# A change to a kernel

A Trainium2 kernel in Tile. Each change is traced through the code before it is run; then its result is given, and at the end why.

## The inputs

From the reference program:

~~~python
kernel_name = 'mk_sandwich_d1_jaxref_r8_31ab17'
~~~

The reference program's inputs, by name, type and shape:

~~~text
L0_attn_x: float32 [8, 256, 256]
L0_attn_w_qkv: float32 [3072, 256]
L0_attn_w_o: float32 [256, 2048]
L0_attn_qn_g: float32 [128]
L0_attn_qn_b: float32 [128]
L0_attn_kn_g: float32 [128]
L0_attn_kn_b: float32 [128]
L0_ffn_gate_w: float32 [8, 256]
L0_ffn_w_gate: float32 [8, 256, 176]
L0_ffn_w_up: float32 [8, 256, 176]
L0_ffn_w_down: float32 [8, 176, 256]
L0_ffn_shgate_w: float32 [256]
L0_ffn_shw_gate: float32 [256, 352]
L0_ffn_shw_up: float32 [256, 352]
L0_ffn_shw_down: float32 [352, 256]
~~~

## The kernel

This version passes the check below.

~~~python
import math
from contextlib import ExitStack
import concourse.bass as bass
import concourse.tile as tile
from concourse import mybir
from concourse.masks import make_identity
from concourse._compat import with_exitstack
F32 = mybir.dt.float32
U32 = mybir.dt.uint32
I32 = mybir.dt.int32
BF16 = mybir.dt.bfloat16
AX = mybir.AxisListType
AF = mybir.ActivationFunctionType
ALU = mybir.AluOpType
PSUM = bass.MemoryType.PSUM
DRAM = bass.MemoryType.DRAM
P = 128
B, S, HID = 8, 256, 256
H, HKV, D = 16, 4, 128
REP = H // HKV
NT = S // P
NTILES = B * NT
KC = HID // P
ROPE_BASE = 1000000.0
EPS = 1e-5
E, TOPK, HE, HS = 8, 2, 176, 352
NSH = -(-HS // P)
NR = E + 1
TB = 256
EH = E * HE + HS
T = B * S
NB = T * TOPK // P + E - 1
LB = 4
NEG = -1.0e30
@with_exitstack
def block_kernel(
    ctx: ExitStack,
    tc: tile.TileContext,
    x,
    wqkvT,
    woT,
    qn_g,
    qn_b,
    kn_g,
    kn_b,
    gwT,
    wg,
    wu,
    wd,
    cos,
    ssin,
    sel,
    out,
):
    nc = tc.nc
    scale = 1.0 / math.sqrt(D)
    HD = D // 2
    const = ctx.enter_context(tc.tile_pool(name="const", bufs=1))
    wpool = ctx.enter_context(tc.tile_pool(name="wpool", bufs=1))
    dram = ctx.enter_context(tc.tile_pool(name="dram", bufs=1, space=DRAM))
    q4pool = ctx.enter_context(tc.tile_pool(name="q4pool", bufs=5))
    small = ctx.enter_context(tc.tile_pool(name="small", bufs=6))
    x_all = const.tile([P, NTILES, HID], F32, name="x_all")
    xfT = const.tile([P, KC, NTILES * P], F32, name="xfT")
    chosen = const.tile([P, NTILES, TOPK, E], F32, name="chosen")
    place = const.tile([P, NTILES, TOPK], F32, name="place")
    share = const.tile([P, NTILES, TOPK + 1], F32, name="share")
    wo_sb = wpool.tile([P, H, HID], F32, tag="wo", name="wo_sb")
    gw_sb = const.tile([P, KC, NR], F32, name="gw_sb")
    sgu_sb = const.tile([P, KC, 2, HS], F32, name="sgu_sb")
    sd_sb = const.tile([P, NSH, HID], F32, name="sd_sb")
    xf_rows = dram.tile([T, HID], F32, name="xf_rows")
    ys = dram.tile([NB * P, HID], F32, name="ys")
    member = const.tile([P, P], F32, name="member")
    cg = {s: const.tile([P, NT, D], F32, name=f"cg_{s}") for s in "qk"}
    sg = {s: const.tile([P, NT, D], F32, name=f"sg_{s}") for s in "qk"}
    bb = {s: const.tile([P, NT, D], F32, name=f"bb_{s}") for s in "qk"}
    def load_x(b):
        nc.sync.dma_start(
            out=x_all[:, b * NT : (b + 1) * NT, :],
            in_=x[b].rearrange("(t p) d -> p t d", p=P),
        )
    w_all = wpool.tile([P, 6, KC, 512], F32, tag="w", name="w_qkv")
    def load_w(g):
        nc.sync.dma_start(
            out=w_all[:, g],
            in_=wqkvT[:, g * 512 : (g + 1) * 512].rearrange("(c p) o -> p c o", p=P),
        )
        return w_all[:, g]
    groups = [4, 5, 0, 1, 2, 3]
    load_x(0)
    w_qkv = {4: load_w(4)}
    sh = ctx.enter_context(tc.tile_pool(name="sh", bufs=2))
    scratch = sh.tile([P, NSH * TB // D, D], F32, tag="hT", name="scratch")
    cos_sb, sin_sb = scratch[:, 0:NT], scratch[:, NT : 2 * NT]
    gb = {}
    for s, ga, ba in (("k", kn_g, kn_b), ("q", qn_g, qn_b)):
        for n, a in (("g", ga), ("b", ba)):
            gb[s, n] = sh.tile([P, 1, D], F32, tag=f"{n}_{s}", name=f"{n}_{s}", bufs=1)
            nc.sync.dma_start(out=gb[s, n][:, 0, :], in_=a.partition_broadcast(P))
        if s == "k":
            nc.sync.dma_start(out=cos_sb, in_=cos.rearrange("(t p) d -> p t d", p=P))
            nc.sync.dma_start(out=sin_sb, in_=ssin.rearrange("(t p) d -> p t d", p=P))
    for g in groups[1:]:
        w_qkv[g] = load_w(g)
        if g == 0:
            load_x(1)
    for b in range(2, B):
        load_x(b)
    nc.sync.dma_start(out=wo_sb, in_=woT.rearrange("(h p) o -> p h o", p=P))
    nc.sync.dma_start(out=gw_sb, in_=gwT.rearrange("(c p) e -> p c e", p=P))
    for j, w in enumerate((wg, wu)):
        nc.sync.dma_start(
            out=sgu_sb[:, :, j, :], in_=w[:, E * HE :].rearrange("(c p) h -> p c h", p=P)
        )
    nc.sync.dma_start(
        out=sd_sb[:, : HS // P, :],
        in_=wd[E * HE : E * HE + HS // P * P, :].rearrange("(c p) d -> p c d", p=P),
    )
    nc.sync.dma_start(out=sd_sb[: HS % P, HS // P, :], in_=wd[E * HE + HS // P * P :, :])
    ident = const.tile([P, P], F32, name="ident")
    make_identity(nc, ident)
    nhalf = const.tile([P, REP], F32, name="nhalf")
    nc.gpsimd.memset(nhalf, -0.5)
    identb = const.tile([P, P], BF16, name="identb")
    mask = const.tile([P, REP, P], BF16, name="mask")
    nc.gpsimd.memset(mask, 0.0)
    nc.gpsimd.affine_select(
        out=mask,
        in_=mask,
        compare_op=ALU.is_ge,
        fill=NEG,
        base=0,
        pattern=[[0, REP], [-1, P]],
        channel_multiplier=1,
    )
    iota_e = const.tile([P, E], F32, name="iota_e")
    nc.gpsimd.iota(
        iota_e, pattern=[[1, E]], base=0, channel_multiplier=0,
        allow_small_or_imprecise_dtypes=True,
    )
    before = const.tile([P, P], BF16, name="before")
    nc.gpsimd.memset(before, 1.0)
    nc.gpsimd.affine_select(
        out=before, in_=before, compare_op=ALU.is_gt, fill=0.0, base=0,
        pattern=[[1, P]], channel_multiplier=-1,
    )
    ones = const.tile([P, P], BF16, name="ones")
    nc.gpsimd.memset(ones, 1.0)
    count = const.tile([P, E], BF16, name="count")
    nc.gpsimd.memset(count, 0.0)
    first = const.tile([P, E], F32, name="first")
    nc.gpsimd.iota(
        first, pattern=[[T, E]], base=0, channel_multiplier=0,
        allow_small_or_imprecise_dtypes=True,
    )
    number = const.tile([P, NTILES], F32, name="number")
    nc.gpsimd.iota(
        number, pattern=[[P, NTILES]], base=0, channel_multiplier=1,
        allow_small_or_imprecise_dtypes=True,
    )
    nc.gpsimd.memset(member, 0.0)
    iota_p = const.tile([P, P], F32, name="iota_p")
    nc.gpsimd.iota(
        iota_p, pattern=[[1, P]], base=0, channel_multiplier=0,
        allow_small_or_imprecise_dtypes=True,
    )
    sqs = []
    for j in range(2):
        sq = const.tile([P, REP, D + 4], F32, name=f"sq_{j}")
        nc.gpsimd.memset(sq[:, :, D : D + 1], EPS)
        sqs.append(sq)
    def tables(s):
        g_b = gb[s, "g"].to_broadcast([P, NT, D])
        o_b = gb[s, "b"].to_broadcast([P, NT, D])
        so = sh.tile([P, NT, D], F32, tag="sl", name=f"so_{s}")
        nc.vector.tensor_mul(cg[s], cos_sb, g_b)
        nc.vector.tensor_mul(bb[s], cos_sb, o_b)
        for lo, hi in ((0, HD), (HD, 0)):
            a, z = slice(lo, lo + HD), slice(hi, hi + HD)
            nc.vector.tensor_mul(sg[s][:, :, a], sin_sb[:, :, a], g_b[:, :, z])
            nc.vector.tensor_mul(so[:, :, a], sin_sb[:, :, a], o_b[:, :, z])
        nc.vector.tensor_add(bb[s], bb[s], so)
        if s == "q":
            for tab in (cg[s], sg[s], bb[s]):
                nc.vector.tensor_scalar_mul(tab, tab, scale)
    def centre(g):
        heads = w_qkv[g].rearrange("p c (h d) -> p (c h) d", d=D)
        wm = small.tile([P, KC * REP], F32, tag="wm", name=f"wm_{g}")
        nc.vector.tensor_reduce(out=wm, in_=heads, axis=AX.X, op=ALU.add)
        nc.vector.tensor_scalar_mul(wm, wm, 1.0 / D)
        nc.vector.tensor_tensor(
            out=heads, in0=heads,
            in1=wm[:, :, None].to_broadcast([P, KC * REP, D]), op=ALU.subtract,
        )
    stats = {}
    def norm_stats(src, name):
        st = small.tile([P, 6], F32, tag="st", name=f"st_{name}")
        mv = small.tile([P, 2], F32, tag="mv", name=f"mv_{name}")
        nc.vector.bn_stats(st, src)
        nc.vector.bn_aggr(mv, st)
        rstd = small.tile([P, 1], F32, tag="rstd", name=f"rstd_{name}")
        nc.vector.tensor_scalar_add(mv[:, 1:2], mv[:, 1:2], EPS)
        nc.gpsimd.tensor_tensor(rstd, mv[:, 1:2], nhalf[:, 0:1], ALU.pow)
        stats[name] = mv[:, 0:1], rstd
    def norm_apply(dst, src, name):
        mean, rstd = stats.pop(name)
        nc.vector.tensor_scalar(dst, src, mean, rstd, ALU.subtract, ALU.mult)
    ps_mm = ctx.enter_context(tc.tile_pool(name="ps_mm", bufs=2, space=PSUM))
    ps_tr = ctx.enter_context(tc.tile_pool(name="ps_tr", bufs=2, space=PSUM))
    ps_sc = ctx.enter_context(tc.tile_pool(name="ps_sc", bufs=2, space=PSUM))
    ps_av = ctx.enter_context(tc.tile_pool(name="ps_av", bufs=1, space=PSUM))
    ps_o = ctx.enter_context(tc.tile_pool(name="ps_o", bufs=1, space=PSUM))
    shared = {}
    def hidden_units(tb, hT, c):
        m = min(P, HS - c * P)
        ts = slice(tb * TB, (tb + 1) * TB)
        pg = ps_mm.tile([P, TB], F32, tag="mm", name=f"g_{tb}_{c}")
        pool, tag = ((ps_av, "av"), (ps_o, "o"))[(tb * NSH + c) % 2]
        pu = pool.tile([P, TB], F32, tag=tag, name=f"u_{tb}_{c}")
        for j, ps in enumerate((pg, pu)):
            for k in range(KC):
                nc.tensor.matmul(
                    ps[:m, :],
                    lhsT=sgu_sb[:, k, j, c * P : c * P + m],
                    rhs=xfT[:, k, ts],
                    start=(k == 0),
                    stop=(k == KC - 1),
                )
        sl = sh.tile([P, TB], F32, tag="sl", name=f"sl_{tb}_{c}")
        nc.scalar.activation(sl[:m, :], pg[:m, :], AF.Silu)
        nc.vector.tensor_mul(hT[:m, c, :], sl[:m, :], pu[:m, :])
    def leave(tb, hT, j):
        i = tb * (TB // P) + j
        ps = ps_sc.tile([P, HID], F32, tag="sc", name=f"sd_{i}")
        for c in range(NSH):
            m = min(P, HS - c * P)
            nc.tensor.matmul(
                ps,
                lhsT=hT[:m, c, j * P : (j + 1) * P],
                rhs=sd_sb[:m, c, :],
                start=(c == 0),
                stop=(c == NSH - 1),
            )
        nc.scalar.activation(
            shared[i // 4][:, i % 4, :], ps, AF.Copy, scale=share[:, i, TOPK : TOPK + 1]
        )
    def shared_steps():
        steps = []
        hT = {}
        def begin(tb):
            hT[tb] = sh.tile([P, NSH, TB], F32, tag="hT", name=f"hT_{tb}")
            if tb % 2 == 0:
                shared[tb // 2] = q4pool.tile([P, 4, HID], F32, tag="q4", name="q4")
        for tb in range(T // TB + 1):
            for c in range(NSH):
                if tb < T // TB:
                    if c == 0:
                        steps.append(lambda tb=tb: (begin(tb), hidden_units(tb, hT[tb], 0)))
                    else:
                        steps.append(lambda tb=tb, c=c: hidden_units(tb, hT[tb], c))
                if c < TB // P and tb > 0:
                    steps.append(lambda tb=tb - 1, j=c: leave(tb, hT[tb], j))
        return steps
    todo = shared_steps()
    def fill(n):
        for f in todo[:n]:
            f()
        del todo[:n]
    with ExitStack() as actx:
        akv = actx.enter_context(tc.tile_pool(name="akv", bufs=2))
        aot = actx.enter_context(tc.tile_pool(name="aot", bufs=12))
        xw = actx.enter_context(tc.tile_pool(name="xw", bufs=2))
        rw = actx.enter_context(tc.tile_pool(name="rw", bufs=3))
        sw = actx.enter_context(tc.tile_pool(name="sw", bufs=3))
        projections = [(g, t) for g in groups for t in range(NT)]
        units = [(g, t, r) for g in range(HKV) for t, r in ((0, 0), (1, 0), (1, 2))]
        NS = len(units)
        assert NS == len(projections)
        seqs = [{"xnT": {}, "qT": {}, "oT": {}} for _ in range(B)]
        now = {}
        def prepare(b, t):
            i = b * NT + t
            norm_stats(x_all[:, i, :], f"x_{i}")
        def prepared(b, t):
            i = b * NT + t
            xn = xw.tile([P, HID], F32, tag="xn", name=f"xn_{i}")
            norm_apply(xn, x_all[:, i, :], f"x_{i}")
            now["xn", i] = xn
        def turn_x(b, t):
            i = b * NT + t
            xn = now.pop(("xn", i))
            tr = ps_tr.tile([P, KC, P], F32, tag="tr", name=f"tx_{i}")
            for c in range(KC):
                nc.tensor.transpose(tr[:, c, :], xn[:, c * P : (c + 1) * P], ident)
            xnT = xw.tile([P, KC, P], F32, tag="xnT", name=f"xnT_{i}", bufs=4)
            nc.vector.tensor_copy(xnT, tr)
            seqs[b]["xnT"][t] = xnT
        def multiply(b, j):
            g, t = projections[j]
            ps = ps_mm.tile([P, REP, D], F32, tag="mm", name=f"qkv_{b}_{j}")
            for c in range(KC):
                nc.tensor.matmul(
                    ps.rearrange("p h d -> p (h d)"),
                    lhsT=seqs[b]["xnT"][t][:, c, :],
                    rhs=w_qkv[g][:, c, :],
                    start=(c == 0),
                    stop=(c == KC - 1),
                )
            now["mm", b, j] = ps
        def square(b, j):
            g, t = projections[j]
            ps = now["mm", b, j]
            if g == 5:
                if t == 0:
                    seqs[b]["v"] = akv.tile([P, NT, HKV * D], F32, tag="v", name=f"v_{b}")
                nc.scalar.copy(seqs[b]["v"][:, t, :], ps.rearrange("p h d -> p (h d)"))
                return
            now["sq", b, j] = sqs[(b * NS + j) % len(sqs)]
            nc.scalar.activation(now["sq", b, j][:, :, :D], ps, AF.Square, scale=D**-0.5)
        def deviation(b, j):
            if projections[j][0] == 5:
                return
            ve = small.tile([P, REP], F32, tag="ves", name=f"ves_{b}_{j}")
            nc.vector.tensor_reduce(
                out=ve, in_=now.pop(("sq", b, j))[:, :, : D + 1], axis=AX.X, op=ALU.add
            )
            now["ve", b, j] = ve
        def power(b, j):
            if projections[j][0] == 5:
                return
            rstd = small.tile([P, REP], F32, tag="rstds", name=f"rstds_{b}_{j}")
            nc.gpsimd.tensor_tensor(rstd, now.pop(("ve", b, j)), nhalf, ALU.pow)
            now["rstd", b, j] = rstd
        def normalise(b, j):
            if projections[j][0] == 5:
                return
            ps, rstd = now.pop(("mm", b, j)), now.pop(("rstd", b, j))
            qn = rw.tile([P, REP, D], F32, tag="qn", name=f"qn_{b}_{j}", bufs=2)
            for h in range(REP):
                nc.scalar.activation(
                    qn[:, h, :], ps[:, h, :], AF.Copy, scale=rstd[:, h : h + 1]
                )
            now["qn", b, j] = qn
        def which(j):
            g, t = projections[j]
            return "k" if g == 4 else "q", t
        def rope_cos(b, j):
            if projections[j][0] == 5:
                return
            s, t = which(j)
            t1 = rw.tile([P, REP, D], F32, tag="t1", name=f"t1_{b}_{j}")
            nc.vector.tensor_mul(
                t1, now["qn", b, j], cg[s][:, t : t + 1, :].to_broadcast([P, REP, D])
            )
            now["t1", b, j] = t1
        def rope_sin(b, j):
            if projections[j][0] == 5:
                return
            s, t = which(j)
            qn = now.pop(("qn", b, j))
            t2 = rw.tile([P, REP, D], F32, tag="t2", name=f"t2_{b}_{j}", bufs=2)
            for lo, hi in ((0, HD), (HD, 0)):
                nc.gpsimd.tensor_tensor(
                    t2[:, :, lo : lo + HD],
                    qn[:, :, hi : hi + HD],
                    sg[s][:, t : t + 1, lo : lo + HD].to_broadcast([P, REP, HD]),
                    ALU.mult,
                )
            now["t2", b, j] = t2
        def rope_offset(b, j):
            if projections[j][0] == 5:
                return
            s, t = which(j)
            t2 = now["t2", b, j]
            nc.gpsimd.tensor_tensor(
                t2, t2, bb[s][:, t : t + 1, :].to_broadcast([P, REP, D]), ALU.add
            )
        def rope_sum(b, j):
            if projections[j][0] == 5:
                return
            t1 = now["t1", b, j]
            nc.vector.tensor_add(t1, t1, now.pop(("t2", b, j)))
        def turn_heads(b, j):
            g, t = projections[j]
            if g == 5:
                return
            if t == 0:
                if g == 4:
                    seqs[b]["kT"] = akv.tile([P, HKV, S], F32, tag="kT", name=f"kT_{b}")
                else:
                    seqs[b]["qT"][g] = q4pool.tile([P, REP, S], F32, tag="q4", name="q4")
            dst = seqs[b]["kT"] if g == 4 else seqs[b]["qT"][g]
            tr = ps_tr.tile([P, REP, P], F32, tag="tr", name=f"tq_{b}_{j}")
            t1 = now.pop(("t1", b, j))
            for h in range(REP):
                nc.tensor.transpose(tr[:, h, :], t1[:, h, :], ident)
            nc.scalar.copy(dst[:, :, t * P : (t + 1) * P], tr)
        def shape(u):
            return (REP, P) if units[u][1] == 0 else (2, 2 * P)
        def score(b, u):
            g, t, r0 = units[u]
            nh, w = shape(u)
            sc = ps_sc.tile([P, nh, w], F32, tag="sc", name=f"sc_{b}_{u}")
            def product(h, k, **flags):
                nc.tensor.matmul(
                    sc[:, h, k * P : (k + 1) * P],
                    lhsT=seqs[b]["qT"][g][:, r0 + h, t * P : (t + 1) * P],
                    rhs=seqs[b]["kT"][:, g, k * P : (k + 1) * P],
                    **flags,
                )
            if t == 1:
                for h in range(nh):
                    product(h, 0, start=True, stop=True)
            nc.tensor.matmul(
                sc[:, :, w - P :], lhsT=identb, rhs=mask[:, :nh, :], start=True, stop=False
            )
            for h in range(nh):
                product(h, t, start=False, stop=(h == nh - 1))
            now["sc", b, u] = sc
        def maximum(b, u):
            nh, w = shape(u)
            nm = small.tile([P, nh], F32, tag="nmx", name=f"nmx_{b}_{u}")
            nc.vector.tensor_reduce(
                out=nm, in_=now["sc", b, u], axis=AX.X, op=ALU.max, negate=True
            )
            now["nm", b, u] = nm
        def exponential(b, u):
            nh, w = shape(u)
            sc, nm = now.pop(("sc", b, u)), now.pop(("nm", b, u))
            ex = sw.tile([P, nh, w], F32, tag="ex", name=f"ex_{b}_{u}")
            rs = small.tile([P, nh], F32, tag="rs", name=f"rs_{b}_{u}")
            for h in range(nh):
                nc.scalar.activation(
                    ex[:, h, :], sc[:, h, :], AF.Exp,
                    bias=nm[:, h : h + 1], accum_out=rs[:, h : h + 1],
                )
            now["ex", b, u], now["rs", b, u] = ex, rs
        def inverse(b, u):
            rr = small.tile([P, shape(u)[0]], F32, tag="rr", name=f"rr_{b}_{u}")
            nc.vector.reciprocal(rr, now.pop(("rs", b, u)))
            now["rr", b, u] = rr
        def weights(b, u):
            nh, w = shape(u)
            ex, rr = now["ex", b, u], now.pop(("rr", b, u))
            if nh == REP:
                nc.gpsimd.tensor_tensor(
                    ex, ex, rr[:, :, None].to_broadcast([P, nh, w]), ALU.mult
                )
            else:
                for h in range(nh):
                    nc.scalar.activation(
                        ex[:, h, :], ex[:, h, :], AF.Copy, scale=rr[:, h : h + 1]
                    )
        def turn_weights(b, u):
            t = units[u][1]
            ex = now.pop(("ex", b, u))
            tr = ps_tr.tile([P, 4, P], F32, tag="tr", name=f"tp_{b}_{u}")
            for c in range(4):
                h, k = (c, 0) if t == 0 else (c % 2, c // 2)
                nc.tensor.transpose(tr[:, c, :], ex[:, h, k * P : (k + 1) * P], ident)
            now["tp", b, u] = tr
        def copy_weights(b, u):
            pT = sw.tile([P, 4 * P], F32, tag="pT", name=f"pT_{b}_{u}", bufs=2)
            nc.vector.tensor_copy(pT, now.pop(("tp", b, u)).rearrange("p c q -> p (c q)"))
            now["pT", b, u] = pT
        def value(b, u):
            g, t, r0 = units[u]
            nh = shape(u)[0]
            if r0 == 0:
                seqs[b]["oT"][g, t] = aot.tile(
                    [P, REP, P], F32, tag="oT", name=f"oT_{b}_{g}_{t}"
                )
                now["av"] = ps_av.tile([P, REP, P], F32, tag="av", name=f"av_{b}_{u}")
            pT = now.pop(("pT", b, u))
            for k in range(t + 1):
                nc.tensor.matmul(
                    now["av"][:, r0 : r0 + nh, :].rearrange("p h q -> p (h q)"),
                    lhsT=seqs[b]["v"][:, k, g * D : (g + 1) * D],
                    rhs=pT[:, k * nh * P : (k + 1) * nh * P],
                    start=(k == 0),
                    stop=(k == t),
                )
        def copy_value(b, u):
            g, t, r0 = units[u]
            if r0 + shape(u)[0] == REP:
                nc.scalar.copy(seqs[b]["oT"][g, t], now["av"])
        def output(b, i):
            t, h = divmod(i, H)
            if h == 0:
                pool, tag = (ps_o, "o") if b + 1 < B else (ps_mm, "mm")
                now["o", b, t] = pool.tile([P, HID], F32, tag=tag, name=f"o_{b}_{t}")
            nc.tensor.matmul(
                now["o", b, t],
                lhsT=seqs[b]["oT"][h // REP, t][:, h % REP, :],
                rhs=wo_sb[:, h, :],
                start=(h == 0),
                stop=(h == H - 1),
            )
        def residual(b, t):
            norm_stats(now["o", b, t], f"o_{b * NT + t}")
        def residual_sum(b, t):
            i = b * NT + t
            y = xw.tile([P, HID], F32, tag="y", name=f"y_{i}")
            norm_apply(y, now.pop(("o", b, t)), f"o_{i}")
            nc.gpsimd.tensor_tensor(x_all[:, i, :], x_all[:, i, :], y, ALU.add)
        def inner(b, t):
            i = b * NT + t
            norm_stats(x_all[:, i, :], f"f_{i}")
        def inner_rows(b, t):
            i = b * NT + t
            xf = xw.tile([P, HID], F32, tag="xf", name=f"xf_{i}")
            norm_apply(xf, x_all[:, i, :], f"f_{i}")
            nc.sync.dma_start(out=xf_rows[i * P : (i + 1) * P, :], in_=xf)
            now["xf", i] = xf
        def turn_inner(b, t):
            i = b * NT + t
            xf = now.pop(("xf", i))
            tr = ps_tr.tile([P, KC, P], F32, tag="tr", name=f"tf_{i}")
            for c in range(KC):
                nc.tensor.transpose(tr[:, c, :], xf[:, c * P : (c + 1) * P], ident)
            nc.scalar.copy(xfT[:, :, i * P : (i + 1) * P], tr)
        def route(b, t):
            i = b * NT + t
            ps = ps_tr.tile([P, NR], F32, tag="tr", name=f"r_{i}")
            for c in range(KC):
                nc.tensor.matmul(
                    ps,
                    lhsT=xfT[:, c, i * P : (i + 1) * P],
                    rhs=gw_sb[:, c, :],
                    start=(c == 0),
                    stop=(c == KC - 1),
                )
            now["r", i] = ps
            m8 = small.tile([P, 8], F32, tag="m8", name=f"m8_{i}")
            nc.vector.max(m8, ps[:, :E])
            i8 = small.tile([P, 8], U32, tag="i8", name=f"i8_{i}")
            nc.vector.max_index(i8, m8, ps[:, :E])
            f8 = small.tile([P, TOPK], F32, tag="f8", name=f"f8_{i}")
            nc.vector.tensor_copy(f8, i8[:, :TOPK])
            nc.vector.tensor_tensor(
                out=chosen[:, i], in0=iota_e[:, None, :].to_broadcast([P, TOPK, E]),
                in1=f8[:, :, None].to_broadcast([P, TOPK, E]), op=ALU.is_equal,
            )
            ch = small.tile([P, E], BF16, tag="ch", name=f"ch_{i}")
            nc.vector.tensor_add(ch, chosen[:, i, 0], chosen[:, i, 1])
            now["ch", i] = ch
            dd = small.tile([P, 2], F32, tag="dd", name=f"dd_{i}")
            nc.vector.tensor_sub(dd[:, 0:1], m8[:, 1:2], m8[:, 0:1])
            nc.vector.tensor_scalar(dd[:, 1:2], ps[:, E:], -1.0, 88.0, ALU.mult, ALU.min)
            ex = small.tile([P, 2], F32, tag="exr", name=f"exr_{i}")
            nc.scalar.activation(ex, dd, AF.Exp)
            now["exr", i] = ex
        def rank(b, t):
            i = b * NT + t
            ch = now.pop(("ch", i))
            ps = ps_tr.tile([P, E], F32, tag="tr", name=f"rank_{i}")
            nc.tensor.matmul(ps, lhsT=before, rhs=ch, start=True, stop=False)
            nc.tensor.matmul(ps, lhsT=ones, rhs=count, start=False, stop=True)
            at = small.tile([P, E], F32, tag="at", name=f"at_{i}")
            nc.vector.tensor_add(at, ps, first)
            nc.vector.tensor_add(count, count, ch)
            pk = small.tile([P, TOPK, E], F32, tag="pk", name=f"pk_{i}")
            nc.vector.tensor_tensor(
                out=pk, in0=chosen[:, i], in1=at[:, None, :].to_broadcast([P, TOPK, E]),
                op=ALU.mult,
            )
            nc.vector.tensor_reduce(out=place[:, i], in_=pk, axis=AX.X, op=ALU.add)
            pu = small.tile([P, TOPK], U32, tag="pu", name=f"pu_{i}")
            nc.vector.tensor_copy(pu, place[:, i])
            pr = small.tile([P, 2, TOPK], U32, tag="pr", name=f"pr_{i}")
            nc.vector.tensor_scalar(pr[:, 0], pu, 7, None, ALU.logical_shift_right)
            nc.vector.tensor_scalar(pr[:, 1], pu, P - 1, None, ALU.bitwise_and)
            rc = small.tile([P, 2, TOPK], F32, tag="rc", name=f"rc_{i}")
            nc.vector.tensor_copy(rc, pr)
            hot = xw.tile([P, TOPK, 2, P], F32, tag="hot", name=f"hot_{i}", bufs=1)
            for k in range(TOPK):
                nc.vector.tensor_scalar(
                    hot[:, k, 0], iota_p, rc[:, 0, k : k + 1], None, ALU.is_equal
                )
                nc.vector.tensor_scalar(
                    hot[:, k, 1], iota_p, rc[:, 1, k : k + 1], number[:, i : i + 1],
                    ALU.is_equal, ALU.mult,
                )
            now["hot", i] = hot
            ex = now.pop(("exr", i))
            sm = small.tile([P, 2], F32, tag="smr", name=f"smr_{i}")
            nc.vector.tensor_scalar_add(sm, ex, 1.0)
            nc.vector.reciprocal(share[:, i, 0::2], sm)
            nc.vector.tensor_mul(share[:, i, 1:2], share[:, i, 0:1], ex[:, 0:1])
        def enter(b, t):
            i = b * NT + t
            hot = now.pop(("hot", i))
            ps = ps_tr.tile([P, P], F32, tag="tr", name=f"in_{i}")
            for k in range(TOPK):
                nc.tensor.matmul(
                    ps, lhsT=hot[:, k, 0], rhs=hot[:, k, 1],
                    start=(k == 0), stop=(k == TOPK - 1),
                )
            nc.vector.tensor_add(member, member, ps)
        LAG = 7
        OUT = LAG + NS
        OUTPUTS = [3, 3, 3, 3, 4, 0] * NT
        def each(f, k, n=NS):
            if 0 <= k < B * n:
                f(*divmod(k, n))
        def ends(s, steps):
            for t in range(NT):
                for f, late in steps:
                    b, i = divmod(s - OUT - NS // NT * t - late, NS)
                    if 0 <= b < B and i == 0:
                        f(b, t)
        def begins(s, steps):
            for f, t, place in steps:
                b, i = divmod(s, NS)
                if i == place and b + 1 < B:
                    f(b + 1, t)
        tables_at = {0: "k", 3: "q"}
        with tc.manual_schedule():
            for t in range(NT):
                prepare(0, t)
                prepared(0, t)
            for t in range(NT):
                turn_x(0, t)
            nc.vector.tensor_copy(identb, ident)
            centre(4)
            for s in range(B * NS + OUT + 5):
                if s in tables_at:
                    tables(tables_at[s])
                if s + 1 < NS and projections[s + 1][1] == 0 and projections[s + 1][0] < 4:
                    centre(projections[s + 1][0])
                u, j = s - LAG, s
                each(normalise, j - 1)
                each(rope_sum, j - 2)
                each(turn_weights, u - 2)
                each(copy_weights, u - 2)
                each(copy_value, u - 3)
                each(inverse, u - 1)
                each(weights, u - 1)
                each(score, u)
                each(maximum, u)
                each(rope_cos, j - 1)
                each(rope_sin, j - 1)
                each(multiply, j)
                each(square, j)
                each(turn_heads, j - 2)
                if s >= OUT + (B - 1) * NS:
                    fill(1 if s < OUT + B * NS else 2)
                ends(s, [(residual, 5), (inner, 6)])
                begins(s, [(prepare, 0, 2), (prepare, 1, 5), (turn_x, 0, 6), (turn_x, 1, 7)])
                ends(s, [(turn_inner, 7), (route, 8), (rank, 9), (enter, 10)])
                each(rope_offset, j - 1)
                each(deviation, j)
                each(power, j)
                ends(s, [(residual_sum, 5), (inner_rows, 6)])
                begins(s, [(prepared, 0, 2), (prepared, 1, 5)])
                each(exponential, u)
                for b, i in [divmod(s - OUT, NS)]:
                    if 0 <= b < B:
                        for o in range(OUTPUTS[i]):
                            output(b, sum(OUTPUTS[:i]) + o)
                each(value, u - 2)
                if s == B * NS:
                    wgu_sb = wpool.tile([P, KC, E * 2 * HE], F32, tag="w", name="wgu_sb")
                    for j, w in enumerate((wg, wu)):
                        for c in range(KC):
                            nc.sync.dma_start(
                                out=wgu_sb[:, c, :].rearrange("p (e g h) -> p e g h", g=2, h=HE)[
                                    :, :, j, :
                                ],
                                in_=w[c * P : (c + 1) * P, : E * HE].rearrange(
                                    "p (e h) -> p e h", h=HE
                                ),
                            )
        wd_sb = wpool.tile([P, KC, E * HID], F32, tag="wo", name="wd_sb")
        nc.gpsimd.memset(wd_sb[:, 1, :], 0.0)
        rows_d = wd[: E * HE, :].rearrange("(e h) d -> h e d", h=HE)
        nc.sync.dma_start(
            out=wd_sb[:, 0, :].rearrange("p (e d) -> p e d", d=HID), in_=rows_d[:P]
        )
        nc.sync.dma_start(
            out=wd_sb[: HE - P, 1, :].rearrange("p (e d) -> p e d", d=HID), in_=rows_d[P:]
        )
    fw = ctx.enter_context(tc.tile_pool(name="fw", bufs=3))
    fc = ctx.enter_context(tc.tile_pool(name="fc", bufs=1))
    blocks = fc.tile([P, NB], F32, name="blocks")
    nc.gpsimd.iota(
        blocks, pattern=[[1, NB]], base=0, channel_multiplier=0,
        allow_small_or_imprecise_dtypes=True,
    )
    part = fc.tile([P, 1], F32, name="part")
    nc.gpsimd.iota(
        part, pattern=[[0, 1]], base=0, channel_multiplier=1,
        allow_small_or_imprecise_dtypes=True,
    )
    steps = fc.tile([P, T // P], F32, name="steps")
    nc.gpsimd.iota(
        steps, pattern=[[P, T // P]], base=0, channel_multiplier=0,
        allow_small_or_imprecise_dtypes=True,
    )
    upto = fc.tile([P, E, E], F32, name="upto")
    nc.gpsimd.memset(upto, 1.0)
    nc.gpsimd.affine_select(
        out=upto, in_=upto, compare_op=ALU.is_ge, fill=0.0, base=0,
        pattern=[[1, E], [-1, E]], channel_multiplier=0,
    )
    hs = []
    for j in range(2):
        h = fc.tile([P, KC * P], F32, name=f"h_{j}")
        nc.gpsimd.memset(h, 0.0)
        hs.append(h)
    load = {}
    def table():
        pn = ps_tr.tile([P, E], F32, tag="tr", name="total")
        nc.tensor.matmul(pn, lhsT=ones, rhs=count, start=True, stop=True)
        n = fc.tile([P, E], F32, name="n")
        nc.vector.tensor_copy(n, pn)
        more = fc.tile([P, E, T // P], F32, name="more")
        nc.vector.tensor_tensor(
            out=more, in0=n[:, :, None].to_broadcast([P, E, T // P]),
            in1=steps[:, None, :].to_broadcast([P, E, T // P]), op=ALU.is_gt,
        )
        nb = fc.tile([P, E], F32, name="nb")
        nc.vector.tensor_reduce(out=nb, in_=more, axis=AX.X, op=ALU.add)
        pre = fc.tile([P, E, E], F32, name="pre")
        nc.vector.tensor_tensor(
            out=pre, in0=upto, in1=nb[:, None, :].to_broadcast([P, E, E]), op=ALU.mult
        )
        end = fc.tile([P, E], F32, name="end")
        nc.vector.tensor_reduce(out=end, in_=pre, axis=AX.X, op=ALU.add)
        past = fc.tile([P, NB, E], F32, name="past")
        nc.vector.tensor_tensor(
            out=past, in0=blocks[:, :, None].to_broadcast([P, NB, E]),
            in1=end[:, None, :].to_broadcast([P, NB, E]), op=ALU.is_ge,
        )
        less = fc.tile([P, E], F32, name="less")
        nc.vector.tensor_scalar(less, nb, -1.0, float(T // P), ALU.mult, ALU.add)
        rows = fc.tile([P, NB, E], F32, name="rows")
        nc.vector.tensor_tensor(
            out=rows, in0=past, in1=less[:, None, :].to_broadcast([P, NB, E]), op=ALU.mult
        )
        row = fc.tile([P, NB], F32, name="row")
        nc.vector.tensor_reduce(out=row, in_=rows, axis=AX.X, op=ALU.add)
        nc.vector.tensor_add(row, row, blocks)
        pick = fc.tile([P, NB], F32, name="pick")
        nc.vector.tensor_scalar(pick, row, part, None, ALU.is_equal)
        load["pick"] = pick
        load["past"], load["nb"], load["end"] = past, nb, end
    def sources():
        ps = ps_tr.tile([P, NB], F32, tag="tr", name="whose")
        nc.tensor.matmul(ps, lhsT=member, rhs=load["pick"], start=True, stop=True)
        src = fc.tile([P, NB], U32, name="src")
        nc.vector.tensor_copy(src, ps)
        load["src"] = src
    def places():
        past, nb, end = load["past"], load["nb"], load["end"]
        eb = fc.tile([1, NB], F32, name="eb")
        nc.vector.tensor_reduce(out=eb, in_=past[:1], axis=AX.X, op=ALU.add)
        nc.vector.tensor_scalar_min(eb, eb, E - 1.0)
        offs = fc.tile([1, 2, NB + LB], I32, name="offs")
        nc.vector.memset(offs, 0)
        for k, w in enumerate((2 * HE, HID)):
            nc.vector.tensor_scalar_mul(offs[:, k, :NB], eb, float(w))
        nc.vector.tensor_sub(end, end, nb)
        nc.vector.scalar_tensor_tensor(end, end, float(P), first, ALU.mult, ALU.subtract)
        nc.vector.tensor_tensor(
            out=chosen.rearrange("p i k e -> p (i k) e"),
            in0=chosen.rearrange("p i k e -> p (i k) e"),
            in1=end[:, None, :].to_broadcast([P, NTILES * TOPK, E]), op=ALU.mult,
        )
        back = fc.tile([P, NTILES, TOPK], F32, name="back")
        nc.vector.tensor_reduce(out=back, in_=chosen, axis=AX.X, op=ALU.add)
        got = fc.tile([P, NTILES * TOPK], U32, name="got")
        nc.vector.tensor_add(
            got, back.rearrange("p i k -> p (i k)"), place.rearrange("p i k -> p (i k)")
        )
        load["offs"], load["got"] = offs, got
    state = {}
    def fetch(b):
        x_b = fw.tile([P, HID], F32, tag="xb", name=f"xb_{b}", bufs=5)
        nc.gpsimd.indirect_dma_start(
            out=x_b, out_offset=None, in_=xf_rows,
            in_offset=bass.IndirectOffsetOnAxis(ap=load["src"][:, b : b + 1], axis=0),
        )
        state["x", b] = x_b
    def turn_block(b):
        tr = ps_tr.tile([P, KC, P], F32, tag="tr", name=f"xt_{b}")
        x_b = state.pop(("x", b))
        for c in range(KC):
            nc.tensor.transpose(tr[:, c, :], x_b[:, c * P : (c + 1) * P], ident)
        xT = fw.tile([P, KC, P], F32, tag="xT", name=f"xT_{b}")
        nc.vector.tensor_copy(xT, tr)
        state["xT", b] = xT
    def open_block(b):
        if b % LB == 0:
            for k, w in enumerate((2 * HE, HID)):
                _, state["at", k] = nc.values_load_multi_w_load_instructions(
                    load["offs"][:, k, b : b + LB],
                    engines=[mybir.EngineType.PE], min_val=0, max_val=(E - 1) * w,
                    skip_runtime_bounds_check_because="an expert's number, at most 7, times w",
                )
        xT = state.pop(("xT", b))
        gu = ps_mm.tile([P, 2 * HE], F32, tag="mm", name=f"gu_{b}")
        off = state["at", 0][b % LB]
        for c in range(KC):
            nc.tensor.matmul(
                gu, lhsT=xT[:, c, :], rhs=wgu_sb[:, c, bass.ds(off, 2 * HE)],
                start=(c == 0), stop=(c == KC - 1),
            )
        sl = fw.tile([P, HE], F32, tag="slb", name=f"slb_{b}")
        nc.scalar.activation(sl, gu[:, :HE], AF.Silu)
        h = hs[b % 2]
        nc.vector.tensor_mul(h[:, :HE], sl, gu[:, HE:])
        state["h", b] = h
        state["doff", b] = state["at", 1][b % LB]
    def turn_hidden(b):
        tr = ps_tr.tile([P, KC, P], F32, tag="tr", name=f"ht_{b}")
        h = state.pop(("h", b))
        for c in range(KC):
            nc.tensor.transpose(tr[:, c, :], h[:, c * P : (c + 1) * P], ident)
        hT = fw.tile([P, KC, P], F32, tag="hTb", name=f"hTb_{b}")
        nc.scalar.copy(hT, tr)
        state["hT", b] = hT
    def close_block(b):
        hT = state.pop(("hT", b))
        py = ps_sc.tile([P, HID], F32, tag="sc", name=f"py_{b}")
        off = state.pop(("doff", b))
        for c in range(KC):
            nc.tensor.matmul(
                py, lhsT=hT[:, c, :], rhs=wd_sb[:, c, bass.ds(off, HID)],
                start=(c == 0), stop=(c == KC - 1),
            )
        y = fw.tile([P, HID], F32, tag="yb", name=f"yb_{b}")
        nc.vector.tensor_copy(y, py)
        nc.sync.dma_start(out=ys[b * P : (b + 1) * P, :], in_=y)
    def collect(i):
        for k in range(TOPK):
            y = fw.tile([P, HID], F32, tag=f"got{k}", name=f"got{k}_{i}", bufs=4)
            j = i * TOPK + k
            nc.gpsimd.indirect_dma_start(
                out=y, out_offset=None, in_=ys,
                in_offset=bass.IndirectOffsetOnAxis(ap=load["got"][:, j : j + 1], axis=0),
            )
            state["y", k, i] = y
    def combine(i):
        y = fw.tile([P, HID], F32, tag="yo", name=f"yo_{i}", bufs=4)
        nc.vector.scalar_tensor_tensor(
            y, state.pop(("y", 0, i)), share[:, i, 0:1], shared[i // 4][:, i % 4, :],
            ALU.mult, ALU.add,
        )
        nc.vector.scalar_tensor_tensor(
            y, state.pop(("y", 1, i)), share[:, i, 1:2], y, ALU.mult, ALU.add
        )
        norm_stats(y, f"d_{i}")
        state["yo", i] = y
    def leave_tile(i):
        y = state.pop(("yo", i))
        norm_apply(y, y, f"d_{i}")
        nc.vector.tensor_add(y, y, x_all[:, i, :])
        nc.sync.dma_start(out=out[i * P : (i + 1) * P, :], in_=y)
    with tc.manual_schedule():
        table()
        fill(4)
        sources()
        AHEAD = 4
        for b in range(AHEAD):
            fetch(b)
        places()
        fill(len(todo))
        for s in range(NB + 3):
            if s + AHEAD < NB:
                fetch(s + AHEAD)
            if s < NB:
                turn_block(s)
            if 0 <= s - 1 < NB:
                open_block(s - 1)
            if 0 <= s - 3:
                close_block(s - 3)
            if 0 <= s - 2 < NB:
                turn_hidden(s - 2)
        for i in range(3):
            collect(i)
        for i in range(NTILES + 1):
            if i < NTILES:
                combine(i)
            if i + 3 < NTILES:
                collect(i + 3)
            if i > 0:
                leave_tile(i - 1)
def kernel(**inputs):
    import numpy as np
    import concourse.bacc as bacc
    from concourse.bass_utils import run_bass_kernel_spmd as run
    a = {k.removeprefix("L0_"): np.asarray(v) for k, v in inputs.items()}
    def joined(parts, axis):
        return np.concatenate(parts, axis=axis)
    inv_freq = (1.0 / ROPE_BASE ** (np.arange(0, D, 2, dtype=np.float32) / np.float32(D)))
    freqs = np.outer(np.arange(S, dtype=np.float32), inv_freq.astype(np.float32))
    cos, sin = (f(freqs).astype(np.float32) for f in (np.cos, np.sin))
    owner = np.minimum(np.arange(EH) // HE, E)
    arrays = {
        "x": a["attn_x"],
        "wqkvT": a["attn_w_qkv"].T,
        "woT": a["attn_w_o"].T,
        "qn_g": a["attn_qn_g"],
        "qn_b": a["attn_qn_b"],
        "kn_g": a["attn_kn_g"],
        "kn_b": a["attn_kn_b"],
        "gwT": joined([a["ffn_gate_w"], a["ffn_shgate_w"][None, :]], 0).T,
        "wg": joined([*a["ffn_w_gate"], a["ffn_shw_gate"]], 1),
        "wu": joined([*a["ffn_w_up"], a["ffn_shw_up"]], 1),
        "wd": joined([*a["ffn_w_down"], a["ffn_shw_down"]], 0),
        "cos": joined([cos, cos], 1),
        "ssin": joined([-sin, sin], 1),
        "sel": (owner[None, :] == np.arange(NR)[:, None]).astype(np.float32),
    }
    arrays = {f"in_{k}": np.ascontiguousarray(v) for k, v in arrays.items()}
    nc = bacc.Bacc("TRN2", target_bir_lowering=False, num_devices=1)
    args = [
        nc.dram_tensor(k, v.shape, mybir.dt.from_np(v.dtype), kind="ExternalInput").ap()
        for k, v in arrays.items()
    ]
    args.append(nc.dram_tensor("out_0", (B * S, HID), F32, kind="ExternalOutput").ap())
    with tile.TileContext(nc) as tc:
        block_kernel(tc, *args)
    r = run(nc, [arrays], core_ids=[0])
    return r.results[0]["out_0"].reshape(B, S, HID)
~~~

## The check

Each version is built for the chip and then run in the instruction-level simulator with its race detector on. The run must end, and the outputs must be finite and agree with the reference within bounds. A version can fail by a data race, a semaphore race, a deadlock, NaN or inf, wrong values, a read of memory that it has not written, or a refusal by the build. The simulator fills memory that was never written with NaN and refuses most reads of bytes that still belong to an earlier tile. Tile gives a tile its slot at its first write; tiles of one tag take their slots in the order in which the code first writes them, while other ready work may be reordered; a deadlock over slots is found when the kernel is built.

## Change 1, to the kernel above

~~~diff
--- before.py
+++ after.py
@@ -62,15 +62,13 @@
     small = ctx.enter_context(tc.tile_pool(name="small", bufs=6))
     x_all = const.tile([P, NTILES, HID], F32, name="x_all")
     xfT = const.tile([P, KC, NTILES * P], F32, name="xfT")
-    chosen = const.tile([P, NTILES, TOPK, E], F32, name="chosen")
-    place = const.tile([P, NTILES, TOPK], F32, name="place")
     share = const.tile([P, NTILES, TOPK + 1], F32, name="share")
     wo_sb = wpool.tile([P, H, HID], F32, tag="wo", name="wo_sb")
     gw_sb = const.tile([P, KC, NR], F32, name="gw_sb")
     sgu_sb = const.tile([P, KC, 2, HS], F32, name="sgu_sb")
     sd_sb = const.tile([P, NSH, HID], F32, name="sd_sb")
     xf_rows = dram.tile([T, HID], F32, name="xf_rows")
-    ys = dram.tile([NB * P, HID], F32, name="ys")
+    ys = dram.tile([TOPK * T + P, HID], F32, name="ys")
     member = const.tile([P, P], F32, name="member")
     cg = {s: const.tile([P, NT, D], F32, name=f"cg_{s}") for s in "qk"}
     sg = {s: const.tile([P, NT, D], F32, name=f"sg_{s}") for s in "qk"}
@@ -154,9 +152,9 @@
         first, pattern=[[T, E]], base=0, channel_multiplier=0,
         allow_small_or_imprecise_dtypes=True,
     )
-    number = const.tile([P, NTILES], F32, name="number")
+    number = const.tile([P, NTILES, TOPK], F32, name="number")
     nc.gpsimd.iota(
-        number, pattern=[[P, NTILES]], base=0, channel_multiplier=1,
+        number, pattern=[[P, NTILES], [T, TOPK]], base=1, channel_multiplier=1,
         allow_small_or_imprecise_dtypes=True,
     )
     nc.gpsimd.memset(member, 0.0)
@@ -538,12 +536,14 @@
             nc.vector.max_index(i8, m8, ps[:, :E])
             f8 = small.tile([P, TOPK], F32, tag="f8", name=f"f8_{i}")
             nc.vector.tensor_copy(f8, i8[:, :TOPK])
+            chosen = small.tile([P, TOPK, E], F32, tag="chosen", name=f"chosen_{i}")
+            now["chosen", i] = chosen
             nc.vector.tensor_tensor(
-                out=chosen[:, i], in0=iota_e[:, None, :].to_broadcast([P, TOPK, E]),
+                out=chosen, in0=iota_e[:, None, :].to_broadcast([P, TOPK, E]),
                 in1=f8[:, :, None].to_broadcast([P, TOPK, E]), op=ALU.is_equal,
             )
             ch = small.tile([P, E], BF16, tag="ch", name=f"ch_{i}")
-            nc.vector.tensor_add(ch, chosen[:, i, 0], chosen[:, i, 1])
+            nc.vector.tensor_add(ch, chosen[:, 0], chosen[:, 1])
             now["ch", i] = ch
             dd = small.tile([P, 2], F32, tag="dd", name=f"dd_{i}")
             nc.vector.tensor_sub(dd[:, 0:1], m8[:, 1:2], m8[:, 0:1])
@@ -562,12 +562,13 @@
             nc.vector.tensor_add(count, count, ch)
             pk = small.tile([P, TOPK, E], F32, tag="pk", name=f"pk_{i}")
             nc.vector.tensor_tensor(
-                out=pk, in0=chosen[:, i], in1=at[:, None, :].to_broadcast([P, TOPK, E]),
+                out=pk, in0=now.pop(("chosen", i)), in1=at[:, None, :].to_broadcast([P, TOPK, E]),
                 op=ALU.mult,
             )
-            nc.vector.tensor_reduce(out=place[:, i], in_=pk, axis=AX.X, op=ALU.add)
+            place = small.tile([P, TOPK], F32, tag="place", name=f"place_{i}")
+            nc.vector.tensor_reduce(out=place, in_=pk, axis=AX.X, op=ALU.add)
             pu = small.tile([P, TOPK], U32, tag="pu", name=f"pu_{i}")
-            nc.vector.tensor_copy(pu, place[:, i])
+            nc.vector.tensor_copy(pu, place)
             pr = small.tile([P, 2, TOPK], U32, tag="pr", name=f"pr_{i}")
             nc.vector.tensor_scalar(pr[:, 0], pu, 7, None, ALU.logical_shift_right)
             nc.vector.tensor_scalar(pr[:, 1], pu, P - 1, None, ALU.bitwise_and)
@@ -579,7 +580,7 @@
                     hot[:, k, 0], iota_p, rc[:, 0, k : k + 1], None, ALU.is_equal
                 )
                 nc.vector.tensor_scalar(
-                    hot[:, k, 1], iota_p, rc[:, 1, k : k + 1], number[:, i : i + 1],
+                    hot[:, k, 1], iota_p, rc[:, 1, k : k + 1], number[:, i, k : k + 1],
                     ALU.is_equal, ALU.mult,
                 )
             now["hot", i] = hot
@@ -693,6 +694,11 @@
         part, pattern=[[0, 1]], base=0, channel_multiplier=1,
         allow_small_or_imprecise_dtypes=True,
     )
+    nowhere = fc.tile([P, 1], F32, name="nowhere")
+    nc.gpsimd.iota(
+        nowhere, pattern=[[0, 1]], base=TOPK * T, channel_multiplier=1,
+        allow_small_or_imprecise_dtypes=True,
+    )
     steps = fc.tile([P, T // P], F32, name="steps")
     nc.gpsimd.iota(
         steps, pattern=[[P, T // P]], base=0, channel_multiplier=0,
@@ -745,36 +751,30 @@
         pick = fc.tile([P, NB], F32, name="pick")
         nc.vector.tensor_scalar(pick, row, part, None, ALU.is_equal)
         load["pick"] = pick
-        load["past"], load["nb"], load["end"] = past, nb, end
+        load["past"] = past
     def sources():
         ps = ps_tr.tile([P, NB], F32, tag="tr", name="whose")
         nc.tensor.matmul(ps, lhsT=member, rhs=load["pick"], start=True, stop=True)
+        at = fc.tile([P, NB], F32, name="at")
+        nc.vector.tensor_scalar(at, ps, -1.0, 0.0, ALU.add, ALU.max)
+        far = fc.tile([P, NB], F32, name="far")
+        nc.vector.tensor_scalar(far, ps, float(T), -float(T), ALU.is_gt, ALU.mult)
         src = fc.tile([P, NB], U32, name="src")
-        nc.vector.tensor_copy(src, ps)
-        load["src"] = src
-    def places():
-        past, nb, end = load["past"], load["nb"], load["end"]
+        nc.vector.tensor_add(src, at, far)
+        none = fc.tile([P, NB], F32, name="none")
+        nc.vector.tensor_scalar(none, ps, 0.0, nowhere, ALU.is_equal, ALU.mult)
+        dst = fc.tile([P, NB], U32, name="dst")
+        nc.vector.tensor_add(dst, at, none)
+        load["src"], load["dst"] = src, dst
+    def owners():
         eb = fc.tile([1, NB], F32, name="eb")
-        nc.vector.tensor_reduce(out=eb, in_=past[:1], axis=AX.X, op=ALU.add)
+        nc.vector.tensor_reduce(out=eb, in_=load["past"][:1], axis=AX.X, op=ALU.add)
         nc.vector.tensor_scalar_min(eb, eb, E - 1.0)
         offs = fc.tile([1, 2, NB + LB], I32, name="offs")
         nc.vector.memset(offs, 0)
         for k, w in enumerate((2 * HE, HID)):
             nc.vector.tensor_scalar_mul(offs[:, k, :NB], eb, float(w))
-        nc.vector.tensor_sub(end, end, nb)
-        nc.vector.scalar_tensor_tensor(end, end, float(P), first, ALU.mult, ALU.subtract)
-        nc.vector.tensor_tensor(
-            out=chosen.rearrange("p i k e -> p (i k) e"),
-            in0=chosen.rearrange("p i k e -> p (i k) e"),
-            in1=end[:, None, :].to_broadcast([P, NTILES * TOPK, E]), op=ALU.mult,
-        )
-        back = fc.tile([P, NTILES, TOPK], F32, name="back")
-        nc.vector.tensor_reduce(out=back, in_=chosen, axis=AX.X, op=ALU.add)
-        got = fc.tile([P, NTILES * TOPK], U32, name="got")
-        nc.vector.tensor_add(
-            got, back.rearrange("p i k -> p (i k)"), place.rearrange("p i k -> p (i k)")
-        )
-        load["offs"], load["got"] = offs, got
+        load["offs"] = offs
     state = {}
     def fetch(b):
         x_b = fw.tile([P, HID], F32, tag="xb", name=f"xb_{b}", bufs=5)
@@ -821,6 +821,19 @@
         hT = fw.tile([P, KC, P], F32, tag="hTb", name=f"hTb_{b}")
         nc.scalar.copy(hT, tr)
         state["hT", b] = hT
+    outs = []
+    apart_sb = fc.tile([P, 1], F32, name="apart_sb")
+    def apart(ins):
+        for o in outs:
+            tc.declare_no_dep(ins.ins, o.ins, reason="rows of different tokens")
+        outs.append(ins)
+    def later(ins):
+        for o in outs:
+            tc.add_manual_dep(
+                ins.ins, o.ins.name,
+                mybir.DependencyInfo(mybir.DependencyClass.Sync, mybir.DependencyReason.DATA),
+                reason="rows of ys",
+            )
     def close_block(b):
         hT = state.pop(("hT", b))
         py = ps_sc.tile([P, HID], F32, tag="sc", name=f"py_{b}")
@@ -832,24 +845,28 @@
             )
         y = fw.tile([P, HID], F32, tag="yb", name=f"yb_{b}")
         nc.vector.tensor_copy(y, py)
-        nc.sync.dma_start(out=ys[b * P : (b + 1) * P, :], in_=y)
+        nc.gpsimd.memset(apart_sb, 0.0)
+        ins = nc.gpsimd.indirect_dma_start(
+            out=ys, out_offset=bass.IndirectOffsetOnAxis(ap=load["dst"][:, b : b + 1], axis=0),
+            in_=y, in_offset=None,
+        )
+        apart(ins)
     def collect(i):
-        for k in range(TOPK):
-            y = fw.tile([P, HID], F32, tag=f"got{k}", name=f"got{k}_{i}", bufs=4)
-            j = i * TOPK + k
-            nc.gpsimd.indirect_dma_start(
-                out=y, out_offset=None, in_=ys,
-                in_offset=bass.IndirectOffsetOnAxis(ap=load["got"][:, j : j + 1], axis=0),
-            )
-            state["y", k, i] = y
+        y = fw.tile([P, TOPK, HID], F32, tag="got", name=f"got_{i}", bufs=4)
+        ins = nc.sync.dma_start(
+            out=y,
+            in_=ys[: TOPK * T, :].rearrange("(k i p) d -> i p k d", k=TOPK, p=P)[i],
+        )
+        later(ins)
+        state["y", i] = y
     def combine(i):
         y = fw.tile([P, HID], F32, tag="yo", name=f"yo_{i}", bufs=4)
         nc.vector.scalar_tensor_tensor(
-            y, state.pop(("y", 0, i)), share[:, i, 0:1], shared[i // 4][:, i % 4, :],
+            y, state["y", i][:, 0, :], share[:, i, 0:1], shared[i // 4][:, i % 4, :],
             ALU.mult, ALU.add,
         )
         nc.vector.scalar_tensor_tensor(
-            y, state.pop(("y", 1, i)), share[:, i, 1:2], y, ALU.mult, ALU.add
+            y, state.pop(("y", i))[:, 1, :], share[:, i, 1:2], y, ALU.mult, ALU.add
         )
         norm_stats(y, f"d_{i}")
         state["yo", i] = y
@@ -865,7 +882,7 @@
         AHEAD = 4
         for b in range(AHEAD):
             fetch(b)
-        places()
+        owners()
         fill(len(todo))
         for s in range(NB + 3):
             if s + AHEAD < NB:
~~~

### Trace

1. The hunks, in order.
- `chosen` and `place` leave `const`; DRAM `ys` goes from 39·128 = 4992 rows to 2·2048+128 = 4224.
- `number` becomes [128,16,2], value 1 + p + 128i + 2048k.
- `route`: `chosen` is a `small` tile, tag "chosen", [128,2,8], 6 slots.
- `rank`: pops `chosen`; `place` is a `small` tile [128,2]; `hot[:, k, 1]` is scaled by `number[:, i, k:k+1]`.
- New iota `nowhere` = 4096 + p, [128,1].
- `table` no longer keeps `nb` and `end`, only `past` of the three; `sources` builds `at`, `far`, `src`, `none`, `dst` from PSUM tile "whose"; `places` shrinks to `owners`.
- New `apart_sb`, `apart` (`declare_no_dep` among scatters), `later` (`add_manual_dep`).
- `close_block`: GpSimd memset of `apart_sb`, then an indirect scatter of `yb` into `ys` by `dst[:, b]`.
- `collect`: one plain Sync DMA into [128,2,256], tag "got", 4 slots; `combine` reads its halves.

2. Is `chosen` alive when read? `route` runs at late 8 and `rank` at late 9. The two tiles of a sequence are 6 steps apart (`NS // NT * t`), so at most one or two of 6 slots are held. The `is_equal` writes all of `chosen` before `tensor_add` and `rank` read it. `place` is written whole by `tensor_reduce` and read by the next copy. The removed readers in `places` were the only later users.

3. Values in `member`. A pair (token n = 128i+p, choice k) with expert e and rank r has `place` = 2048e + r. `enter` adds 1 + n + 2048k at row `place >> 7`, column `place & 127`. A token's two choices come from `max_index` as two experts, and ranks within an expert are distinct, so each cell receives one value. The range is 1..4096, whole numbers held in fp32; 0 means empty. The "whose" matmul selects one row of `member` per block by the one-hot `pick`.

4. `src` and `dst` for a PSUM value v:
- v = 0: `at` = max(−1,0) = 0, `far` = 0, `src` = 0, `none` = 4096+p, `dst` = 4096+p.
- v = 1 (n=0, k=0): `src` 0, `dst` 0.
- v = 2048 (n=2047, k=0): `is_gt` false, `src` 2047, `dst` 2047.
- v = 2049 (n=0, k=1): `at` 2048, `far` −2048, `src` 0, `dst` 2048.
- v = 4096: `src` 2047, `dst` 4095.

`src` stays within the 2048 rows of `xf_rows`; `dst` tops out at 4223, the last row of `ys`. Each new VectorE instruction has one PSUM input, `nowhere` is an fp32 [128,1] pointer scalar in SBUF, and `nowhere` is written by its iota. The three reads of `ps` sit on one engine, so no bank pair arises.

5. Surplus blocks. With total = Σ`nb` ≤ 39, a block b ≥ total has `past` = 1 for all 8 experts, so `row` = b + 128 − total ≥ 128. No partition matches, `pick` is zero, v = 0 throughout, and the block goes to rows 4096..4223. For a used block, `row` = 16e + (b − start of e), which is the matching row of `member`.

6. Are indices unique inside one scatter, as the Trainium skill page "DMA: Bandwidth & Descriptors" demands? Filled slots carry distinct `k·2048 + n` below 4096. Empty slots carry 4096+p, one per partition. The demand is met per DMA.

7. Coverage for `collect`. All 4096 pairs appear in exactly one block, so rows 0..4095 are each written once. `ys[: TOPK * T, :]` viewed as "(k i p)" gives row k·2048 + 128i + p at `y[p, k]`, matching `dst`. For i = 0 these are rows 0..127 and 2048..2175; for i = 15, rows 1920..2047 and 3968..4095. The spare rows are never read, and `share[:, i, k]` pairs with the right half.

8. Do two different scatters write the same bytes? Each expert's last block holds 128·nb − n empty slots, at its highest partitions. Slots number 39·128 = 4992 and pairs 4096, so 896 empty slots map onto only 128 spare rows. By counting, some spare row is written by at least 7 different scatters whatever the routing. As an example, with counts near 512, total is about 32 to 39; any surplus block writes all of 4096..4223, and every partly filled block writes row 4223. The stated reason "rows of different tokens" is false for these rows.

9. What orders those writers? `apart(ins)` removes the edge from each scatter to every earlier one in `outs`. What the printed lines leave:
- Issue order on the GpSimd queue. The same skill page states that DMAs through one engine or queue are not ordered in their writes, that nothing orders them across the 16 engines, and that only a wait on the completion semaphore does.
- Tag "yb", 3 slots: the copy into `yb_b` waits for the release of `yb_{b-3}`, which includes scatter b−3's completion. So scatter b follows scatter b−3 and, through VectorE's order, earlier ones. Scatters b−1 and b−2 use other slots.
- `nc.gpsimd.memset(apart_sb, 0.0)`: touches only `apart_sb`, which no DMA reads or writes. It waits at most on the previous memset and says nothing of a scatter's completion.
- `fetch` on the same queue waits on "xb" slots and `xf_rows`, never on `ys`.

So pairs (b, b−1) and (b, b−2) are unordered by any printed line.

10. Do such neighbours overlap? Two adjacent surplus blocks overlap on all 128 spare rows. With total = 38, block 38 is surplus and block 37, the last block of expert 7, shares its empty partitions; 896 − 128 = 768 empty slots then lie over 8 last blocks, 96 on average, so block 37 very probably has some. With total = 39 there is no surplus: the 896 empties lie in last blocks about 5 apart, which the "yb" chain would order. That case needs seven or eight experts just past a multiple of 128, averaging 112 empties each, and is improbable. For total ≤ 37, blocks 37 and 38 both write rows 4096..4223 with no wait between them: a write-write race in DRAM. The data is never read, yet the check counts the race itself.

11. `later(ins)` adds a Sync edge between each collect and all 39 scatters, with the waiting instruction first, in the same argument order as `apart`. The body of `add_manual_dep` is not printed; if the edge ran the other way against the tracked read of `ys`, the build would find a cycle. The call as written intends collect after scatter, which closes the read side. The bodies of `declare_no_dep` and the detector are likewise not printed.

12. Space and slots. "got" is 4 × 2 KiB, equal to the former two tags of 4 × 1 KiB. `const` drops over 1 KiB; additions are a few hundred bytes. `collect(0..2)` precede `combine(0)`, and `collect(i+3)` follows `combine(i)`, so at most 3 or 4 of 4 slots are held. `owners` writes `offs` before `open_block(0)`.

13. Weighing. Indices, bounds, coverage and values hold, so wrong values, NaN and unwritten reads are not expected. A refusal or cycle from the manual edges rests on unseen code and is only possible. The fault shown by printed lines is the unordered overlap of neighbouring scatters on rows 4096..4223, met in the block loop before any collect, and present for nearly every routing. The forecast is a data race; a pass would need the detector to accept `declare_no_dep` as a waiver or to ignore indirect destinations.

Verdict before the run: it fails with a data race (chance of passing: 35 in 100).

### Result

The version failed with a data race.

~~~text
RaceCondition: Single-core race (core 0)
WRITE(ys_77) without proper synchronization with prior op WRITE(ys_77) that updates DMASW2_49 to 160, but this WRITE only waited on DMASW2_49 >= 144. Both are SDMA packets (numbered per (queue, engine) ring, over the whole run, in the order their producers registered them): prior is packet #74 on SWDGE queue 0 (qPoolDynamic) engine 4; current is packet #75 on SWDGE queue 0 (qPoolDynamic) engine 4: same ring (engine 4), but no packet from #74 up to (not including) #75 carries DMB or WB, and a bit on the later packet itself orders nothing before it. Remedy: DMB or WB on the earlier packet (or on [cut]
Prior Instruction I-8308 :  PL DMACopy wait:S[DVE_49]>=1295 out=[dt.float32@ys_77_set:[[256, 4224], [1, 256]]] in=[dt.float32@yb_35_8303_set:[[256, 128], [1, 256]], dt.uint32@dst_6936_set+35:[[39, 128], [1, 1]], R[Pool_last_index_8306]] queue=qPoolDynamic mode=Copy oob_is_err=True cce_op=AluOpType.bypass single_packet=False ant_dge_precooked=False  update:S[DMASW2_49]+=16
Current Instruction I-8328 :  PL DMACopy wait:S[DVE_49]>=1297 out=[dt.float32@ys_77_set:[[256, 4224], [1, 256]]] in=[dt.float32@yb_36_8323_set:[[256, 128], [1, 256]], dt.uint32@dst_6936_set+36:[[39, 128], [1, 1]], R[Pool_last_index_8326]] queue=qPoolDynamic mode=Copy oob_is_err=True cce_op=AluOpType.bypass single_packet=False ant_dge_precooked=False  update:S[DMASW3_49]+=16
~~~

## Trying a fix

Step 10 found this fault: the message's prior and current scatters, I-8308 (`dst` column 35) and I-8328 (column 36), share spare rows of `ys_77`. DMASW2_49 reaches 160 against a wait for 144. Separate spare rows per block make the `apart` claim true; the remedy text is cut.

~~~diff
--- before.py
+++ after.py
@@ -69,5 +69,5 @@
     sd_sb = const.tile([P, NSH, HID], F32, name="sd_sb")
     xf_rows = dram.tile([T, HID], F32, name="xf_rows")
-    ys = dram.tile([TOPK * T + P, HID], F32, name="ys")
+    ys = dram.tile([TOPK * T + NB * P, HID], F32, name="ys")
     member = const.tile([P, P], F32, name="member")
     cg = {s: const.tile([P, NT, D], F32, name=f"cg_{s}") for s in "qk"}
@@ -695,7 +695,7 @@
         allow_small_or_imprecise_dtypes=True,
     )
-    nowhere = fc.tile([P, 1], F32, name="nowhere")
+    nowhere = fc.tile([P, NB], F32, name="nowhere")
     nc.gpsimd.iota(
-        nowhere, pattern=[[0, 1]], base=TOPK * T, channel_multiplier=1,
+        nowhere, pattern=[[P, NB]], base=TOPK * T, channel_multiplier=1,
         allow_small_or_imprecise_dtypes=True,
     )
@@ -763,5 +763,5 @@
         nc.vector.tensor_add(src, at, far)
         none = fc.tile([P, NB], F32, name="none")
-        nc.vector.tensor_scalar(none, ps, 0.0, nowhere, ALU.is_equal, ALU.mult)
+        nc.vector.scalar_tensor_tensor(none, ps, 0.0, nowhere, ALU.is_equal, ALU.mult)
         dst = fc.tile([P, NB], U32, name="dst")
         nc.vector.tensor_add(dst, at, none)
~~~

Empty slots now go to 4096 + 128b + p, at most 9087, inside the 9088 rows of `ys`; filled slots stay below 4096. All scatters are therefore disjoint. The new instruction has one PSUM input, and the values are exact in fp32. `nowhere` grows by 152 bytes per partition, a small space risk. A later semaphore or read race on the collects could have been hidden, but `later` names every scatter, so a pass is likely. Chance of passing: 88 in 100.

The patched version passed the check.

The pass confirms that `apart` is accepted once the scatters share no row. The patch cures the fault: it separates the destinations, keeps the scatters' overlap and the direct collects, and gives up 4864 more rows of DRAM `ys`. The message names no rows; that blocks 35 and 36 shared spare rows follows because filled slots of different blocks never coincide and the patch moved only the spare rows. The patched version was not run on a chip.

## Why change 1 failed

The rule, from the Trainium skill page "DMA: Bandwidth & Descriptors": a shared queue or ring does not order two DMA writes; a wait on the completion semaphore does. Before the change each block stored its own 128 rows of `ys` by a plain DMA, so no two stores met.

On a chip (not run) the writes would be unordered too, but `collect` reads only `ys[: TOPK * T, :]`, so the output is unharmed.

The trace in hindsight. Steps 8 and 9 decided it: shared spare rows, and neighbouring scatters left unordered by `apart`.

Step 4, "Each new VectorE instruction has one PSUM input": only `at`, `far` and `none` read `ps`. The adds that write `src` and `dst` have no PSUM input, so the true statement is at most one.

Step 10, "seven or eight experts": seven hold at most 7·127 = 889 empties, under 896, so all eight must have empty slots, and an average of 112 fits only eight.

Step 12, "additions are a few hundred bytes": `at`, `far`, `none`, `dst` take 4·156 = 624 bytes and `chosen` 6·64 = 384, already 1008.

Step 11 rested on unprinted bodies. The failing run settles that the manual edges built without a cycle and that `declare_no_dep` is no waiver to the detector. The patched version reached the collects and passed with `later` in place. Step 10 pointed at blocks 37 and 38; 35 and 36 came first.

To carry over. When a change removes Tile's dependency between indirect scatters into one tensor, check that destination rows are disjoint across scatters, padding rows for empty slots included, and not only within one DMA; scatters that do share a row need a wait or an explicit GpSimd drain that covers the earlier one's completion.
